# A change to a kernel

A Trainium2 kernel in raw Bass. Each change is traced through the code before it is run; then its result is given, and at the end why.

## The inputs

From the reference program:

~~~python
kernel_name = 'mk_gnn_preln_d4_gnn_r8_3bf275'
~~~

The reference program's inputs, by name, type and shape:

~~~text
x: float32 [6250, 64]
src: int32 [200000]
dst: int32 [200000]
edge_type_8: int32 [200000]
edge_weight: float32 [200000]
L0_gnn_w1: float32 [64, 64]
L0_gnn_b1: float32 [64]
L0_gnn_w2: float32 [64, 64]
L0_gnn_b2: float32 [64]
L1_gnn_W1: float32 [128, 64]
L1_gnn_b1: float32 [64]
L1_gnn_W2: float32 [64, 64]
L1_gnn_b2: float32 [64]
L2_gnn_W_self: float32 [64, 64]
L2_gnn_b_self: float32 [64]
L2_gnn_W_neigh: float32 [64, 64]
L2_gnn_b_neigh: float32 [64]
L3_gnn_basis1: float32 [4, 64, 64]
L3_gnn_comp1: float32 [8, 4]
L3_gnn_root1: float32 [64, 64]
L3_gnn_bias1: float32 [64]
L3_gnn_basis2: float32 [4, 64, 64]
L3_gnn_comp2: float32 [8, 4]
L3_gnn_root2: float32 [64, 64]
L3_gnn_bias2: float32 [64]
~~~

## The kernel

This version passes the check below. Parts that the changes do not touch are left out, as marked.

~~~python
import concourse.bass as bass
from concourse import mybir
from contextlib import ExitStack
N = 6250
E = 200000
D = 64
T = 8
NB = 4
P = 128
J = 50
NPAD = P * J
G = 4
# ... lines 13 to 18 left out
AW = D + T
JG = 10
NG = J // JG
# ... lines 22 to 24 left out
EPS = 1e-5
ROUND = 1.5 * 2.0 ** 23
def gnn_kernel(nc, x, src, dst, typ, wgt, dst_row, prev_row, typ_row,
# ... lines 28 to 34 left out
    AX = mybir.AxisListType
    tab = nc.dram_tensor("node_table", [NPAD, D], f32).ap()
# ... lines 37 to 41 left out
    with ExitStack() as ctx:
        def sb(name, shape, dt=f32):
            return ctx.enter_context(nc.sbuf_tensor(name, shape, dt))
        def sem(name):
            return ctx.enter_context(nc.semaphore(name))
# ... lines 47 to 52 left out
        xs = sb("xs", [P, J, D])
        hs = sb("hs", [P, J, D])
        ws = sb("ws", [P, J, D])
        es = sb("es", [P, J, D])
        rs = sb("rs", [P, J, D])
        ax = sb("ax", [P, J, AW])
        cnt = sb("cnt", [P, J, T])
        odeg = sb("odeg", [P, J])
        deg = sb("deg", [P, J])
        dmask = sb("dmask", [P, J])
        gcnf = sb("gcnf", [P, J])
        meanf = sb("meanf", [P, J])
        csum = sb("csum", [P, J])
        pre = sb("pre", [P, 1])
        st = [sb(f"st{n}", [P, J]) for n in range(3)]
# ... lines 68 to 71 left out
        dst_e, fa = part(es, 0), part(es, 1)
        fb, typ_e = part(rs, 0), part(rs, 1)
        row_d, row_p = part(ax, 0), part(ax, 1)
# ... lines 75 to 82 left out
        bd = {n: sb(f"bd_{n}", [P, P]) for n in ("g1", "g2", "ea", "eb", "sf", "ng", "r1", "r2")}
        bias = {n: sb(f"bias_{n}", [P, D]) for n in ("g1", "g2", "ea", "sf", "ng", "r1", "r2")}
        ew2 = sb("ew2", [D, D])
        eb2 = sb("eb2", [D, 1])
        wz = [sb(f"wz{n}", [P, 2, T * D]) for n in range(2)]
# ... lines 88 to 100 left out
        tsl = sb("tsl", [P, 2, JG * D])
        cuts = [K * G * AW, 2 * SC, 2 * SC, 2 * SC, 2 * SC]
        shared = sb("shared", [P, max(sum(cuts), 2 * 5 * T * D)])
        at = [sum(cuts[:n]) for n in range(len(cuts))]
# ... lines 105 to 107 left out
        ysl = shared[:, 0:2 * 5 * T * D].rearrange("p (b j n) -> p b j n", b=2, j=5)
# ... lines 109 to 113 left out
        def bank(n, w=512):
            return ps[:, 512 * n:512 * n + w]
        def wide(n):
            return ps[:, 1024 * n:1024 * n + JG * D]
        s_edge = sem("edges_loaded")
        s_x = sem("x_loaded")
# ... lines 120 to 133 left out
        s_tabrdy = sem("table_values_ready")
        s_tab = sem("table_written")
        s_tot = sem("partition_totals_ready")
        s_pre = sem("partition_prefix_summed")
# ... lines 138 to 144 stand in the diff
        s_turn = sem("rows_transposed")
        s_scan = sem("superchunks_scanned")
        s_back = sem("scans_transposed_back")
        s_evac = sem("scan_rows_evacuated")
# ... lines 149 to 159 left out
        s_lin = sem("node_features_ready")
        s_lt = sem("node_groups_transposed")
        s_lc = sem("node_transposes_copied")
# ... lines 163 to 173 stand in the diff
        s_go_pe = sem("products_begun")
        s_fin = sem("result_ready")
        s_out = sem("result_written")
        MLP = 1
        NPASS = 5
        idx_tab = [src_i, src_i, src_i, srct_i, srct_i]
# ... lines 180 to 189 stand in the diff
        def steps(eng, count, per, body, lag=0):
            for i in range(PEEL):
                for k in range(per):
# ... lines 193 to 203 left out
        n_w = 2 * len(bd) + len(bias) + 2 + 6 + 1
        block = ctx.enter_context(nc.Block())
        @block.sync
        def _(sp):
            sp.dma_start(src_i[:, 0:NCH], src).then_inc(s_edge, 16)
            sp.dma_start(xs[:, :, :], x.rearrange("(p j) d -> p j d", j=J)).then_inc(s_x, 16)
            sp.dma_start(row_d.bitcast(i32), dst_row).then_inc(s_row, 16)
            sp.dma_start(row_p.bitcast(i32), prev_row).then_inc(s_row, 16)
            sp.dma_start(row_t.bitcast(i32), typ_row).then_inc(s_row, 16)
            sp.dma_start(dst_e.bitcast(i32), dst).then_inc(s_row, 16)
            sp.dma_start(typ_e.bitcast(i32), typ).then_inc(s_row, 16)
            sp.wait_ge(s_flag, 1)
            pad = K * SC // P
            for row_dram, row in ((keep_d, keep_r), (typ_d, typ_r)):
                sp.dma_start(row_dram[0:EP].rearrange("(p m) -> p m", p=P), row).then_inc(s_rowd, 16)
                sp.dma_start(row_dram[EP:EP + K * SC].rearrange("(p m) -> p m", p=P), row[:, 0:pad]
                             ).then_inc(s_rowd, 16)
            sp.wait_ge(s_zs, 1)
            for n, (w, b) in {"g1": (gcn_w1, gcn_b1), "g2": (gcn_w2, gcn_b2),
                              "ea": (edge_w1[0:D, :], edge_b1), "eb": (edge_w1[D:2 * D, :], None),
                              "sf": (self_wT, self_b), "ng": (neigh_wT, neigh_b),
                              "r1": (root1, bias1), "r2": (root2, bias2)}.items():
                sp.dma_start(bd[n][0:D, 0:D], w).then_inc(s_w, 16)
                sp.dma_start(bd[n][D:P, D:P], w).then_inc(s_w, 16)
                if b is not None:
                    sp.dma_start(bias[n][:, :], b[None, :].to_broadcast([P, D])).then_inc(s_w, 16)
            sp.dma_start(ew2[:, :], edge_w2).then_inc(s_w, 16)
            sp.dma_start(eb2[:, :], edge_b2[:, None]).then_inc(s_w, 16)
            for n, (ba, co) in enumerate(((basis1, comp1), (basis2, comp2))):
                for h in range(2):
                    sp.dma_start(bas[n][D * h:D * h + D, :, :], ba.rearrange("b i o -> i b o")).then_inc(s_w, 16)
# ... lines 235 to 249 stand in the diff
                             ).then_inc(s_keep[k], 16)
                if q == MLP:
                    sp.dma_start(axe[:, k, :, :],
                                 spread[bass.ds(s * SC, SC), :].rearrange("(p g) d -> p g d", g=G)
                                 ).then_inc(s_axe[k], 16)
                    sp.dma_start(typb[D:AW, k, :], typ_d[bass.ds(s * SC, SC)][None, :].to_broadcast([T, SC])
                                 ).then_inc(s_axe[k], 16)
            def edge_pass(q):
                if q == MLP:
                    sp.wait_ge(s_scat, 16 * J)
                for k in range(K):
                    since(sp, s_keep[k], 16 * KEEPF * q)
                    loads(q, k, k)
                def step(s, i, k, live):
                    sp.wait_ge(s_evac, q * NS + s + 1)
                    sp.dma_start(scans[bass.ds(s * SC, SC), :].rearrange("(p g) d -> p g d", g=G),
# ... lines 266 to 289 stand in the diff
            for b in bd.values():
                nc.gpsimd.memset(b[:, :], 0.0)
            for w in wz:
# ... lines 293 to 303 left out
            nc.gpsimd.memset(lower[:, :], 0.0).then_inc(s_const, 1)
            pool.wait_ge(s_const, 1)
            nc.gpsimd.affine_select(out=ident[:, :], in_=ident[:, :], compare_op=ALU.not_equal, fill=1.0,
# ... lines 307 to 316 stand in the diff
                def step(s, i, k, live):
                    pool.wait_ge(s_idx, q * IDXF + s + 1)
                    since(pool, s_turn, q * NS + s - (K - 1))
                    pool.sem_inc(s_go_pool, 1)
                    for g in range(G):
                        nc.gpsimd.indirect_dma_start(gat[:, k, g, :], None, table[:, :],
                                                     bass.IndirectOffsetOnAxis(ap=idx[:, k, g:g + 1], axis=0)
# ... lines 324 to 326 left out
                    pool.wait_ge(s_dump[k], 16 * NI * (q + 1))
                if q == 0:
                    pool.wait_ge(s_endi, 1)
# ... lines 330 to 340 stand in the diff
                edge_pass(q)
        @block.scalar
        def _(act):
            act.wait_ge(s_zs, 1)
            for z in range(zero_parts):
# ... lines 346 to 369 stand in the diff
                    if q == MLP and live(0):
                        act.wait_ge(s_hsum, s + 1)
                        nc.scalar.activation(hsm[0:D, k % 2, :], hsm[0:D, k % 2, :], ACT.Relu).then_inc(s_relu, 1)
                    if q == MLP and live(1):
                        b = (k - 1) % 2
                        act.wait_ge(s_mlp, s)
                        since(act, s_scan, q * NS + s - 2)
                        nc.scalar.activation(zed[0:D, b, :], bank(6)[0:D, :], ACT.Relu,
                                             bias=eb2[:, 0:1]).then_inc(s_zed, 1)
                        act.wait_ge(s_wsum, s)
                        nc.scalar.copy(inv_s[:, bass.ds((s - 1) * G, G)], bank(7, G)).then_inc(s_wev, 1)
                    if live(lag):
                        i1, k1 = lagged(i, k, lag)
                        act.wait_ge(s_back, q * NS + s - lag + 1)
                        since(act, s_dump[k1], 16 * (q * NI + i1))
# ... lines 385 to 457 stand in the diff
                link(v.tensor_scalar(q, q, ROUND, None, ALU.subtract))
                link(v.scalar_tensor_tensor(out=r, in0=q, scalar=-float(J), in1=f, op0=ALU.mult, op1=ALU.add))
# ... lines 460 to 465 stand in the diff
            link(v.tensor_copy(hi_s[:, :], fb))
            v.scalar_tensor_tensor(out=srct_i[:, 0:NCH], in0=fa, scalar=float(T), in1=typ_e.bitcast(i32),
                                   op0=ALU.mult, op1=ALU.add)
            link(v.memset(odeg[:, :], 0.0))
            dve.wait_ge(s_const, 2)
            def count_sources(s, i, k, live):
                if live(0):
                    b = k % 2
                    since(dve, s_hist, s - 1)
                    for rows_, ids, vals, w in ((oh[:, b, :, :], iota_hi, hi_s, P), (ol[:, b, :, :], iota_lo, lo_s, J)):
                        last = v.tensor_tensor(rows_, ids[:, :, :],
                                               vals[:, bass.ds(s * HB, HB)].unsqueeze(1).to_broadcast([P, w, HB]),
                                               ALU.is_equal)
                    last.then_inc(s_oh, 1)
                if live(1):
                    dve.wait_ge(s_hist, s)
                    since(dve, s_histr, s - 1)
# ... lines 483 to 492 stand in the diff
            link(v.tensor_copy(fa, dst_e.bitcast(i32)))
            split(fa, fb, fa)
            v.tensor_copy(hi_s[:, :], fb)
            link(v.scalar_tensor_tensor(out=lo_s[:, :], in0=fa, scalar=float(T), in1=typ_e.bitcast(i32),
                                        op0=ALU.mult, op1=ALU.add))
# ... lines 498 to 500 left out
            link(v.tensor_tensor(bd["ea"][:, :], bd["ea"][:, :], bd["eb"][:, :], ALU.subtract))
            for n in range(2):
                for b in range(NB):
                    last = v.tensor_tensor(wprod[:, :, b, :], bas[n][:, b, :].unsqueeze(1).to_broadcast([P, T, D]),
                                           com[n][:, :, b:b + 1].to_broadcast([P, T, D]), ALU.mult)
                link(last)
                for h in range(2):
                    half = slice(D * h, D * h + D)
                    last = v.tensor_reduce(out=wz[n][half, h, :].rearrange("p (t o) -> p t o", t=T),
                                           in_=wprod[half, :, :, :].rearrange("p t b o -> p t o b"),
                                           axis=AX.X, op=ALU.add)
                link(last)
            def edge_pass(q):
# ... lines 514 to 517 left out
                def step(s, i, k, live):
                    b = k % 2
                    if live(0):
                        dve.wait_ge(s_gat[k], 16 * G * (q * NI + i + 1))
                        v.tensor_copy(idx[:, k, :], idx_tab[q][:, bass.ds((s + K) * G, G)]).then_inc(s_idx, 1)
                        if scale is not None:
                            v.tensor_tensor(gat[:, k, :, :], gat[:, k, :, :],
                                            scale[:, bass.ds(s * G, G)].unsqueeze(2).to_broadcast([P, G, D]),
                                            ALU.mult).then_inc(s_scl, 1)
                    if q == 0 and live(0):
                        since(dve, s_cc, s - 1)
                        v.tensor_tensor(oh[:, b, :, 0:G], iota_hi[:, :, 0:G],
                                        hi_s[:, bass.ds(s * G, G)].unsqueeze(1).to_broadcast([P, P, G]),
                                        ALU.is_equal)
                        v.tensor_tensor(olt[:, b, :, :], iota_lt[:, :, :],
                                        lo_s[:, bass.ds(s * G, G)].unsqueeze(1).to_broadcast([P, J * T, G]),
                                        ALU.is_equal).then_inc(s_coh, 1)
                    if q == MLP and live(0):
                        dve.wait_ge(s_turn, q * NS + s + 1)
                        dve.wait_ge(s_keep[k], 16 * (q * KEEPF + i + 1))
                        since(dve, s_fil, s)
                        v.tensor_tensor_scan(fil[0:AW, b, :], keep[:, k, :], bank(4 + b)[0:AW, :],
                                             fil[0:AW, 1 - b, SC - 1:SC], ALU.mult, ALU.add).then_inc(s_fil, 1)
                        dve.wait_ge(s_fil, s + 1)
                        since(dve, s_mlp, s - 1)
                        v.tensor_tensor(hsm[0:D, b, :], bank(b)[0:D, :], fil[0:D, b, :], ALU.add).then_inc(s_hsum, 1)
                        dve.wait_ge(s_axe[k], 32 * (i + 1))
                        since(dve, s_wsum, s - 1)
                        v.scalar_tensor_tensor(out=tpr[D:AW, b, :], in0=typb[D:AW, k, :], scalar=typc[D:AW, 0:1],
                                               in1=fil[D:AW, b, :], op0=ALU.is_equal, op1=ALU.mult
                                               ).then_inc(s_tpr, 1)
                    if q == 0 and live(1):
                        dve.wait_ge(s_cc, s)
                        since(dve, s_ccr, s - 1)
                        c = cnt[:, :, :].rearrange("p j t -> p (j t)")
                        v.tensor_tensor(c, c, bank(4 + (1 - b), J * T), ALU.add).then_inc(s_ccr, 1)
                    if live(1):
# ... lines 555 to 558 left out
                        else:
                            dve.wait_ge(s_turn, q * NS + s)
                            dve.wait_ge(s_keep[k1], 16 * (q * KEEPF + i1 + 1))
                            values, op = bank(1 - b)[0:D, :], ALU.add
                        since(dve, s_scan, q * NS + s - 1)
                        since(dve, s_back, q * NS + s - 2)
# ... lines 565 to 572 stand in the diff
            v.tensor_tensor_scan(csum[:, :], ones[:, :], deg[:, :], 0.0, ALU.mult, ALU.add).then_inc(s_tot, 1)
            link(v.tensor_scalar(dmask[:, :], deg[:, :], 1.0, None, ALU.min))
            dve.wait_ge(s_pre, 1)
            link(v.tensor_copy(pre[:, :], bank(6, 1)))
            link(v.tensor_scalar(csum[:, :], csum[:, :], pre[:, 0:1], None, ALU.add))
            v.tensor_scalar(end_i[:, :], csum[:, :], -1.0, 0.0, ALU.add, ALU.max).then_inc(s_endi, 1)
            link(v.tensor_tensor(st[2][:, :], csum[:, :], deg[:, :], ALU.subtract))
# ... lines 580 to 640 stand in the diff
            def count_sources(s, i, k, live):
                b = k % 2
                pe.wait_ge(s_oh, s + 1)
                since(pe, s_histr, s - 1)
                for c in range(HB):
                    last = nc.tensor.matmul(bank(b, J), oh[:, b, :, c], ol[:, b, :, c],
# ... lines 647 to 690 stand in the diff
                scaled = sum(w is not None for w in wgt_tab[:q])
                def by_edge(a, g):
                    return a.rearrange("d (p g) -> d g p", g=G)[:, g, :]
                def step(s, i, k, live):
                    b = k % 2
                    if live(0):
# ... lines 697 to 700 left out
                        if mlp:
                            since(pe, s_hsum, s - 1)
                        else:
                            since(pe, s_scan, q * NS + s - 1)
                        pe.sem_inc(s_go_pe, 1)
                        for g in range(G):
                            last = nc.tensor.transpose(by_edge(bank(b)[0:D, :], g), gat[:, k, g, :], ident[:, :])
                        if mlp:
                            pe.wait_ge(s_axe[k], 32 * (i + 1))
                            since(pe, s_tpr, s - 1)
                            pe.sem_inc(s_go_pe, 1)
                            for g in range(G):
                                last = nc.tensor.transpose(by_edge(bank(4 + b)[0:AW, :], g), axe[:, k, g, :],
                                                           ident[:, :])
                        last.then_inc(s_turn, 1)
                    if q == 0 and live(0):
                        pe.wait_ge(s_coh, s + 1)
                        since(pe, s_ccr, s - 1)
                        for g in range(G):
                            last = nc.tensor.matmul(bank(4 + b, J * T), oh[:, b, :, g], olt[:, b, :, g],
                                                    start=(g == 0), stop=(g == G - 1))
                        last.then_inc(s_cc, 1)
                    if mlp and live(1):
                        pe.wait_ge(s_relu, s)
                        since(pe, s_zed, s - 1)
                        pe.sem_inc(s_go_pe, 1)
                        nc.tensor.matmul(bank(6)[0:D, :], ew2[:, :], hsm[0:D, 1 - b, :],
                                         start=True, stop=True).then_inc(s_mlp, 1)
                        pe.wait_ge(s_tpr, s)
                        since(pe, s_wev, s - 1)
                        for g in range(G):
                            last = nc.tensor.matmul(bank(7)[:, g:g + 1], by_edge(tpr[D:AW, 1 - b, :], g),
                                                    ones[D:AW, 0:1], start=True, stop=True)
                        last.then_inc(s_wsum, 1)
                    if live(lag):
                        b1 = (k - lag) % 2
                        pe.wait_ge(s_scan, q * NS + s - lag + 1)
                        since(pe, s_evac, q * NS + s - lag - 1)
                        pe.sem_inc(s_go_pe, 1)
                        for g in range(G):
                            last = nc.tensor.transpose(bank(2 + b1)[:, g * D:g * D + D],
                                                       by_edge(scn[:, b1, :], g), ident[0:D, 0:D])
                        last.then_inc(s_back, 1)
                steps(pe, NI, K, step, lag)
# ... lines 745 to 771 stand in the diff
    import concourse.bacc as _bacc
    from concourse import mybir as _mybir
    from concourse.bass_utils import run_bass_kernel_spmd as _run
# ... lines 775 to 782 left out
    before = _np.concatenate([_np.full(1, -1, dst.dtype), dst[:-1]])
    x = _np.concatenate([a["x"], _np.zeros((NPAD - N, D), a["x"].dtype)])
    data = [
        ("x", x), ("src", by_superchunk(src)), ("dst", by_superchunk(dst)), ("typ", by_superchunk(typ)),
        ("wgt", by_superchunk(pad(a["edge_weight"], 0))),
        ("dst_row", dst.reshape(P, NCH)), ("prev_row", before.reshape(P, NCH)), ("typ_row", typ.reshape(P, NCH)),
# ... lines 789 to 797 left out
    for name, value in data:
        arrays[f"in_{name}"] = _np.ascontiguousarray(value)
        args.append(nc.dram_tensor(f"in_{name}", value.shape, _mybir.dt.from_np(value.dtype), kind="ExternalInput").ap())
    out = nc.dram_tensor("out_0", (N, D), _mybir.dt.float32, kind="ExternalOutput").ap()
# ... lines 802 to 804 left out
~~~

## The check

Each version is built for the chip and then run in the instruction-level simulator with its race detector on. The run must end, and the outputs must be finite and agree with the reference within bounds. A version can fail by a data race, a semaphore race, a deadlock, NaN or inf, wrong values, a read of memory that it has not written, or a refusal by the build. The simulator fills memory that was never written with NaN and refuses most reads of bytes that still belong to an earlier tile.

## Change 1, to the kernel above

~~~diff
--- before.py
+++ after.py
@@ -138,7 +138,7 @@
         s_endi = sem("end_index_ready")
         s_sprd = sem("spread_rows_ready")
         s_scat = sem("spread_rows_scattered")
-        s_ends = sem("end_rows_gathered")
+        s_ends = [sem(f"end_rows_gathered{g}") for g in range(NG)]
         s_idx = sem("index_slots_filled")
         s_gat = [sem(f"rows_gathered{k}") for k in range(K)]
         s_scl = sem("rows_scaled")
@@ -163,11 +163,12 @@
         s_lm = sem("node_groups_multiplied")
         s_le = sem("node_products_read")
         s_ym = sem("typed_columns_multiplied")
-        s_yv = sem("typed_columns_read_by_vector")
-        s_ya = sem("typed_columns_read_by_scalar")
+        s_ya = sem("typed_columns_read")
         s_yd = [sem(f"typed_rows_written{k}") for k in range(2)]
         s_sq = sem("sqrt_input_ready")
         s_rt = sem("sqrt_done")
+        s_mean = sem("means_of_x_ready")
+        s_cen = sem("x_centred_and_squared")
         s_gi = sem("gelu_input_ready")
         s_go = sem("gelu_done")
         s_go_pool = sem("gathers_begun")
@@ -180,10 +181,39 @@
         wgt_tab = [None, None, wgt_s, inv_s, inv_s]
         IDXF = NS + K
         KEEPF = NI + 1
-        LIN = ["g1", "g2", "ea", "eb", "sf", "ng", "y0", "r1", "y1", "r2"]
-        HY = J // 2
-        def plain_before(n):
-            return sum(not m.startswith("y") for m in LIN[:n])
+        ORDER_T, ORDER_M = [], []
+        for t in range(NG + 2):
+            for name, g in (("g2", t - 1), ("ab", t - 2), ("g1", t)):
+                if 0 <= g < NG:
+                    ORDER_T.append((name, g))
+                    ORDER_M += [("ea", g), ("eb", g)] if name == "ab" else [(name, g)]
+        ORDER_T += [("sf", g) for g in range(NG)]
+        ORDER_M += [("sf", g) for g in range(NG)]
+        for t in range(NG + 1):
+            if t > 0:
+                ORDER_T.append(("y0", t - 1))
+            if t < NG:
+                ORDER_T.append(("ng", t))
+                ORDER_M.append(("ng", t))
+            if t > 0:
+                ORDER_M.append(("y0", t - 1))
+        for name in ("r1", "y1", "r2"):
+            ORDER_T += [(name, g) for g in range(NG)]
+            ORDER_M += [(name, g) for g in range(NG)]
+        BY_VECTOR = [key for key in ORDER_T if key[0] != "g2"]
+        PLAIN = [key for key in ORDER_M if key[0] not in ("y0", "y1")]
+        def product_slot(key):
+            return 3 if key[0] in ("ng", "r1", "r2") else 2 + PLAIN.index(key) % 2
+        def slot_read(key):
+            before = [n for n, other in enumerate(PLAIN[:PLAIN.index(key)]) if product_slot(other) == product_slot(key)]
+            return before[-1] + 1 if before else 0
+        def features_used(c):
+            if c < 2:
+                return 0
+            name, g = ORDER_T[c - 2]
+            return ORDER_M.index(("eb" if name == "ab" else name, g)) + 1
+        def plain_until(name):
+            return max(n for n, key in enumerate(PLAIN) if key[0] == name) + 1
         def since(eng, semaphore, value):
             if not isinstance(value, int) or value > 0:
                 eng.wait_ge(semaphore, value)
@@ -235,15 +265,16 @@
                 sp.dma_start(com[n][:, :, :], co[None, :, :].to_broadcast([P, T, NB])).then_inc(s_w, 16)
             sp.dma_start(wgt_s[:, :], wgt).then_inc(s_w, 16)
             sp.wait_ge(s_rowd, 64)
-            def table(q, rows):
-                sp.wait_ge(s_tabrdy, q + 1)
-                sp.dma_start(tab.rearrange("(p j) d -> p j d", j=J), rows[:, :, :]).then_inc(s_tab, 16)
+            def table(q, rows, parts):
+                for g in range(parts):
+                    c = slice(g * J // parts, (g + 1) * J // parts)
+                    sp.wait_ge(s_tabrdy, 1 + (q - 1) * NG + g + 1 if q else 1)
+                    sp.dma_start(tab.rearrange("(p j) d -> p j d", j=J)[:, c, :], rows[:, c, :]).then_inc(s_tab, 16)
             def typed_table(m):
                 rows = ytab.rearrange("(p j t) d -> p j (t d)", j=J, t=T)
                 for y in range(J // 5):
                     c = 5 * y + 5
-                    sp.wait_ge(s_yv, m * HY + (c + 1) // 2)
-                    sp.wait_ge(s_ya, m * HY + c // 2)
+                    sp.wait_ge(s_ya, m * J + c)
                     sp.dma_start(rows[:, 5 * y:c, :], ysl[:, y % 2, :, :]).then_inc(s_yd[y % 2], 16)
             def loads(q, s, k):
                 sp.dma_start(keep[:, k, :], keep_d[bass.ds(s * SC, SC)][None, :].to_broadcast([AW, SC])
@@ -266,24 +297,26 @@
                                  dmp[:, k, :, :]).then_inc(s_dump[k], 16)
                     loads(q, s + K, k)
                 steps(sp, NI, K, step)
-            table(0, ws)
+            table(0, ws, 1)
             edge_pass(0)
-            table(1, ws)
+            table(1, ws, NG)
             edge_pass(1)
             for k in range(K):
                 sp.wait_ge(s_axe[k], 32 * KEEPF)
-            table(2, hs)
+            table(2, hs, NG)
             edge_pass(2)
             typed_table(0)
             edge_pass(3)
             typed_table(1)
             edge_pass(4)
-            sp.wait_ge(s_fin, 1)
-            sp.dma_start(out.rearrange("(p j) d -> p j d", j=J), ws[0:N // J, :, :]).then_inc(s_out, 16)
+            for g in range(NG):
+                c = slice(g * JG, g * JG + JG)
+                sp.wait_ge(s_fin, g + 1)
+                sp.dma_start(out.rearrange("(p j) d -> p j d", j=J)[:, c, :], ws[0:N // J, c, :]).then_inc(s_out, 16)
             for k in range(K):
                 sp.wait_ge(s_dump[k], 16 * NI * NPASS)
                 sp.wait_ge(s_keep[k], 16 * KEEPF * NPASS)
-            sp.wait_ge(s_out, 16)
+            sp.wait_ge(s_out, 16 * NG)
         @block.gpsimd
         def _(pool):
             nc.gpsimd.memset(zero[:, :], 0.0)
@@ -307,10 +340,15 @@
                                     base=0, pattern=[[-1, P]], channel_multiplier=1)
             nc.gpsimd.affine_select(out=lower[:, :], in_=lower[:, :], compare_op=ALU.is_ge, fill=1.0,
                                     base=0, pattern=[[-1, P]], channel_multiplier=1).then_inc(s_const, 1)
+            pool.wait_ge(s_mean, 1)
+            nc.gpsimd.tensor_tensor(hs[:, :, :], xs[:, :, :], st[2][:, :].unsqueeze(2).to_broadcast([P, J, D]),
+                                    ALU.subtract).then_inc(s_cen, 1)
+            pool.wait_ge(s_cen, 1)
+            nc.gpsimd.tensor_tensor(ws[:, :, :], hs[:, :, :], hs[:, :, :], ALU.mult).then_inc(s_cen, 1)
             def edge_pass(q):
                 table = tab if q < 3 else ytab
                 if q < 3:
-                    pool.wait_ge(s_tab, 16 * (q + 1))
+                    pool.wait_ge(s_tab, 16 * (1 + q * NG))
                 else:
                     for y in range(2):
                         pool.wait_ge(s_yd[y], 16 * NG * (q - 2))
@@ -330,11 +368,12 @@
                 for j in range(J):
                     nc.gpsimd.indirect_dma_start(es[:, j, :], None, scans[:, :],
                                                  bass.IndirectOffsetOnAxis(ap=end_i[:, j:j + 1], axis=0)
-                                                 ).then_inc(s_ends, 16)
+                                                 ).then_inc(s_ends[j // JG], 16)
             edge_pass(0)
-            pool.wait_ge(s_sprd, 1)
             pool.wait_ge(s_zero, 16 * zero_parts)
             for j in range(J):
+                if j % JG == 0:
+                    pool.wait_ge(s_sprd, j // JG + 1)
                 nc.gpsimd.indirect_dma_start(spread[:, :], bass.IndirectOffsetOnAxis(ap=start_i[:, j:j + 1], axis=0),
                                              ax[:, j, :], None).then_inc(s_scat, 16)
             for q in range(1, NPASS):
@@ -346,24 +385,24 @@
                 r = min(zero_per, zero_rows - z * zero_per)
                 act.dma_start(spread[z * zero_per:z * zero_per + r, :].rearrange("(p r) d -> p (r d)", p=P),
                               zero[:, 0:r // P * AW]).then_inc(s_zero, 16)
-            def root(n):
-                act.wait_ge(s_sq, n + 1)
-                nc.scalar.activation(st[1][:, :], st[0][:, :], ACT.Sqrt).then_inc(s_rt, 1)
-            def keep_transposed(c):
+            roots = [0]
+            def root(c=slice(0, J)):
+                roots[0] += 1
+                act.wait_ge(s_sq, roots[0])
+                nc.scalar.activation(st[1][:, c], st[0][:, c], ACT.Sqrt).then_inc(s_rt, 1)
+            def keep_transposed(name, g):
+                c = ORDER_T.index((name, g))
                 act.wait_ge(s_lt, c + 1)
-                since(act, s_lm, c - 1)
+                since(act, s_lm, features_used(c))
                 nc.scalar.copy(tsl[:, c % 2, :], wide(c % 2)).then_inc(s_lc, 1)
-            def product(n):
-                for g in range(NG):
-                    keep_transposed(n * NG + g)
-            def typed(n, m):
-                for g in range(NG):
-                    keep_transposed(n * NG + g)
-                    for j in range(g * JG + 1, g * JG + JG, 2):
-                        act.wait_ge(s_ym, m * J + j + 1)
-                        y = j // 5
-                        since(act, s_yd[y % 2], 16 * (m * NG + y // 2))
-                        nc.scalar.copy(ysl[:, y % 2, j % 5, :], bank(4 + j % 4)).then_inc(s_ya, 1)
+            def typed(m, g):
+                for j in range(g * JG, g * JG + JG):
+                    act.wait_ge(s_ym, m * J + j + 1)
+                    y = j // 5
+                    since(act, s_yd[y % 2], 16 * (m * NG + y // 2))
+                    nc.scalar.copy(ysl[:, y % 2, j % 5, :], bank(4 + j % 2)).then_inc(s_ya, 1)
+            def group(g):
+                return slice(g * JG, g * JG + JG)
             def edge_pass(q):
                 lag = 2 if q == MLP else 1
                 def step(s, i, k, live):
@@ -385,73 +424,87 @@
                         nc.scalar.copy(dmp[:, k1, :, :].rearrange("p g d -> p (g d)"),
                                        bank(2 + k1 % 2, G * D)).then_inc(s_evac, 1)
                 steps(act, NI, K, step, lag)
-            root(0)
-            root(1)
+            root()
+            root()
             act.wait_ge(s_w, 16 * n_w)
             edge_pass(0)
-            root(2)
-            product(0)
-            act.wait_ge(s_gi, 1)
-            nc.scalar.activation(hs[:, :, :], hs[:, :, :], ACT.Gelu).then_inc(s_go, 1)
-            product(1)
-            root(3)
-            product(2)
-            product(3)
+            root()
+            for t in range(NG + 2):
+                if 0 <= t - 1 < NG:
+                    keep_transposed("g2", t - 1)
+                if 0 <= t - 2 < NG:
+                    keep_transposed("ab", t - 2)
+                if 0 <= t - 1 < NG:
+                    root(group(t - 1))
+                if t < NG:
+                    keep_transposed("g1", t)
+                    act.wait_ge(s_gi, t + 1)
+                    nc.scalar.activation(hs[:, group(t), :], hs[:, group(t), :], ACT.Gelu).then_inc(s_go, 1)
             edge_pass(1)
-            root(4)
-            product(4)
+            for g in range(NG):
+                root(group(g))
+            for g in range(NG):
+                keep_transposed("sf", g)
             edge_pass(2)
-            product(5)
-            root(5)
-            typed(6, 0)
-            product(7)
+            for t in range(NG + 1):
+                if t > 0:
+                    keep_transposed("y0", t - 1)
+                if t < NG:
+                    keep_transposed("ng", t)
+                    root(group(t))
+                if t > 0:
+                    typed(0, t - 1)
+            for g in range(NG):
+                keep_transposed("r1", g)
             edge_pass(3)
-            typed(8, 1)
-            product(9)
+            for g in range(NG):
+                keep_transposed("y1", g)
+                typed(1, g)
+            for g in range(NG):
+                keep_transposed("r2", g)
             edge_pass(4)
             act.wait_ge(s_zero, 16 * zero_parts)
         @block.vector
         def _(dve):
             v = nc.vector
-            chained, roots, lins = [0], [0], [0]
+            chained, roots = [0], [0]
             def link(ins):
                 chained[0] += 1
                 ins.then_inc(s_v, 1)
                 dve.wait_ge(s_v, chained[0])
-            def rsqrt(result, made):
+            def root_input(made):
                 made.then_inc(s_sq, 1)
+            def rsqrt(result, c=slice(0, J)):
                 roots[0] += 1
                 dve.wait_ge(s_rt, roots[0])
-                link(v.reciprocal(result, st[1][:, :]))
-            def cols(a, w=D):
-                return a.unsqueeze(2).to_broadcast([P, J, w])
+                link(v.reciprocal(result, st[1][:, c]))
+            def cols(a, w=J):
+                return a.unsqueeze(2).to_broadcast([P, w, D])
             def rows(a, n=J):
                 return a[:, :].unsqueeze(1).to_broadcast([P, n, D])
-            def layernorm(last):
-                link(v.tensor_reduce(out=st[0][:, :], in_=xs[:, :, :], axis=AX.X, op=ALU.add))
-                link(v.tensor_scalar(st[2][:, :], st[0][:, :], 1.0 / D, None, ALU.mult))
-                link(v.tensor_tensor(hs[:, :, :], xs[:, :, :], cols(st[2][:, :]), ALU.subtract))
-                link(v.tensor_tensor(ws[:, :, :], hs[:, :, :], hs[:, :, :], ALU.mult))
-                link(v.tensor_reduce(out=st[0][:, :], in_=ws[:, :, :], axis=AX.X, op=ALU.add))
-                rsqrt(st[2][:, :], v.tensor_scalar(st[0][:, :], st[0][:, :], 1.0 / D, EPS, ALU.mult, ALU.add))
-                last(v.scalar_tensor_tensor(out=hs[:, :, :], in0=hs[:, :, :], scalar=0.0,
-                                            in1=cols(st[2][:, :]), op0=ALU.max, op1=ALU.mult))
-            def features(ins):
-                ins.then_inc(s_lin, 1)
-            def product(n, write, first=None):
+            def group(g):
+                return slice(g * JG, g * JG + JG)
+            def centre(c):
+                link(v.tensor_reduce(out=st[0][:, c], in_=xs[:, c, :], axis=AX.X, op=ALU.add))
+                link(v.tensor_scalar(st[2][:, c], st[0][:, c], 1.0 / D, None, ALU.mult))
+                link(v.tensor_tensor(hs[:, c, :], xs[:, c, :], cols(st[2][:, c], JG), ALU.subtract))
+                link(v.tensor_tensor(ws[:, c, :], hs[:, c, :], hs[:, c, :], ALU.mult))
+                link(v.tensor_reduce(out=st[0][:, c], in_=ws[:, c, :], axis=AX.X, op=ALU.add))
+                root_input(v.tensor_scalar(st[0][:, c], st[0][:, c], 1.0 / D, EPS, ALU.mult, ALU.add))
+            def norm(c):
+                rsqrt(st[2][:, c], c)
+                return v.scalar_tensor_tensor(out=hs[:, c, :], in0=hs[:, c, :], scalar=0.0,
+                                              in1=cols(st[2][:, c], JG), op0=ALU.max, op1=ALU.mult)
+            def product(name, g, write):
+                key = (name, g)
+                dve.wait_ge(s_lm, ORDER_M.index(key) + 1)
+                write(group(g), wide(product_slot(key)).rearrange("p (j d) -> p j d", d=D)).then_inc(s_le, 1)
+            def products(name, write):
                 for g in range(NG):
-                    o = plain_before(n) * NG + g
-                    dve.wait_ge(s_lm, n * NG + g + 1)
-                    write(slice(g * JG, g * JG + JG), wide(2 + o % 2).rearrange("p (j d) -> p j d", d=D)
-                          ).then_inc(s_le, 1)
-                dve.wait_ge(s_le, (plain_before(n) + 1) * NG)
-            def typed(n, m):
-                for g in range(NG):
-                    for j in range(g * JG, g * JG + JG, 2):
-                        dve.wait_ge(s_ym, m * J + j + 1)
-                        y = j // 5
-                        since(dve, s_yd[y % 2], 16 * (m * NG + y // 2))
-                        v.tensor_copy(ysl[:, y % 2, j % 5, :], bank(4 + j % 4)).then_inc(s_yv, 1)
+                    product(name, g, write)
+                dve.wait_ge(s_le, plain_until(name))
+            def end_rows(q, g):
+                dve.wait_ge(s_ends[g], 16 * JG * (q + 1))
             def split(f, q, r):
                 link(v.tensor_scalar(q, f, 1.0 / J, -(J - 1) / (2.0 * J), ALU.mult, ALU.add))
                 link(v.tensor_scalar(q, q, ROUND, None, ALU.add))
@@ -460,6 +513,9 @@
             dve.wait_ge(s_row, 80)
             v.tensor_tensor(keep_r, row_d.bitcast(i32), row_p.bitcast(i32), ALU.is_equal)
             v.tensor_copy(typ_r, row_t.bitcast(i32)).then_inc(s_flag, 1)
+            dve.wait_ge(s_x, 16)
+            link(v.tensor_reduce(out=st[0][:, :], in_=xs[:, :, :], axis=AX.X, op=ALU.add))
+            v.tensor_scalar(st[2][:, :], st[0][:, :], 1.0 / D, None, ALU.mult).then_inc(s_mean, 1)
             dve.wait_ge(s_edge, 16)
             link(v.tensor_copy(fa, src_i[:, 0:NCH]))
             split(fa, fb, lo_s[:, :])
@@ -483,10 +539,15 @@
                     v.tensor_tensor(odeg[:, :], odeg[:, :], bank((k - 1) % 2, J), ALU.add).then_inc(s_histr, 1)
             steps(dve, NHB // 2, 2, count_sources, 1)
             dve.wait_ge(s_histr, NHB)
-            rsqrt(odeg[:, :], v.tensor_scalar(st[0][:, :], odeg[:, :], 1.0, None, ALU.max))
-            dve.wait_ge(s_x, 16)
-            layernorm(link)
-            v.tensor_tensor(ws[:, :, :], hs[:, :, :], cols(odeg[:, :]), ALU.mult).then_inc(s_tabrdy, 1)
+            dve.wait_ge(s_cen, 2)
+            link(v.tensor_reduce(out=st[0][:, :], in_=ws[:, :, :], axis=AX.X, op=ALU.add))
+            root_input(v.tensor_scalar(st[0][:, :], st[0][:, :], 1.0 / D, EPS, ALU.mult, ALU.add))
+            rsqrt(st[2][:, :])
+            root_input(v.tensor_scalar(st[0][:, :], odeg[:, :], 1.0, None, ALU.max))
+            rsqrt(odeg[:, :])
+            link(v.tensor_tensor(odeg[:, :], odeg[:, :], st[2][:, :], ALU.mult))
+            v.scalar_tensor_tensor(out=ws[:, :, :], in0=hs[:, :, :], scalar=0.0, in1=cols(odeg[:, :]),
+                                   op0=ALU.max, op1=ALU.mult).then_inc(s_tabrdy, 1)
             def fill_index(q):
                 v.tensor_copy(idx[:, :, :].rearrange("p k g -> p (k g)"), idx_tab[q][:, 0:K * G]).then_inc(s_idx, K)
             fill_index(0)
@@ -565,8 +626,6 @@
                         v.tensor_tensor_scan(scn[:, 1 - b, :], keep[0:D, k1, :], values,
                                              scn[:, b, SC - 1:SC], ALU.mult, op).then_inc(s_scan, 1)
                 steps(dve, NI, K, step, 1)
-            def pass_ends(q):
-                dve.wait_ge(s_ends, 16 * J * (q + 1))
             edge_pass(0)
             dve.wait_ge(s_ccr, NS)
             link(v.tensor_reduce(out=deg[:, :], in_=cnt[:, :, :], axis=AX.X, op=ALU.add))
@@ -580,61 +639,83 @@
             link(v.tensor_tensor(st[2][:, :], st[2][:, :], nid[:, :], ALU.subtract))
             link(v.tensor_tensor(st[2][:, :], st[2][:, :], dmask[:, :], ALU.mult))
             link(v.tensor_tensor(start_i[:, :], st[2][:, :], nid[:, :], ALU.add))
-            rsqrt(gcnf[:, :], v.tensor_scalar(st[0][:, :], deg[:, :], 1.0, None, ALU.max))
+            root_input(v.tensor_scalar(st[0][:, :], deg[:, :], 1.0, None, ALU.max))
+            rsqrt(gcnf[:, :])
             link(v.tensor_tensor(gcnf[:, :], gcnf[:, :], dmask[:, :], ALU.mult))
             link(v.reciprocal(meanf[:, :], st[0][:, :]))
             link(v.tensor_tensor(meanf[:, :], meanf[:, :], dmask[:, :], ALU.mult))
             link(v.tensor_scalar(cnt[:, :, :], cnt[:, :, :], 1.0, None, ALU.max))
             link(v.reciprocal(ax[:, :, D:AW], cnt[:, :, :]))
             link(v.tensor_tensor(xs[:, :, :], xs[:, :, :], rows(bias["g2"]), ALU.add))
-            pass_ends(0)
-            features(v.tensor_tensor(ws[:, :, :], es[:, :, :], cols(gcnf[:, :]), ALU.mult))
-            product(0, lambda c, o: v.tensor_tensor(hs[:, c, :], o, rows(bias["g1"], JG), ALU.add))
-            dve.sem_inc(s_gi, 1)
-            dve.wait_ge(s_go, 1)
-            dve.sem_inc(s_lin, 1)
-            product(1, lambda c, o: v.tensor_tensor(xs[:, c, :], o, xs[:, c, :], ALU.add))
-            layernorm(features)
-            product(2, lambda c, o: v.tensor_tensor(ax[:, c, 0:D], o, rows(bias["ea"], JG), ALU.add))
-            dve.sem_inc(s_sprd, 1)
-            dve.sem_inc(s_lin, 1)
-            product(3, lambda c, o: v.tensor_copy(ws[:, c, :], o))
-            dve.sem_inc(s_tabrdy, 1)
+            for t in range(NG + 2):
+                if 0 <= t - 2 < NG:
+                    norm(group(t - 2)).then_inc(s_lin, 1)
+                if 0 <= t - 1 < NG:
+                    c = group(t - 1)
+                    product("g2", t - 1, lambda c, o: v.tensor_tensor(xs[:, c, :], o, xs[:, c, :], ALU.add))
+                    dve.wait_ge(s_le, PLAIN.index(("g2", t - 1)) + 1)
+                    centre(c)
+                if 0 <= t - 2 < NG:
+                    product("ea", t - 2, lambda c, o: v.tensor_tensor(ax[:, c, 0:D], o, rows(bias["ea"], JG), ALU.add))
+                    product("eb", t - 2, lambda c, o: v.tensor_copy(ws[:, c, :], o))
+                    dve.wait_ge(s_le, PLAIN.index(("eb", t - 2)) + 1)
+                    dve.sem_inc(s_sprd, 1)
+                    dve.sem_inc(s_tabrdy, 1)
+                if t < NG:
+                    c = group(t)
+                    end_rows(0, t)
+                    v.tensor_tensor(ws[:, c, :], es[:, c, :], cols(gcnf[:, c], JG), ALU.mult).then_inc(s_lin, 1)
+                    product("g1", t, lambda c, o: v.tensor_tensor(hs[:, c, :], o, rows(bias["g1"], JG), ALU.add))
+                    dve.wait_ge(s_le, PLAIN.index(("g1", t)) + 1)
+                    dve.sem_inc(s_gi, 1)
             fill_index(1)
             edge_pass(1)
-            pass_ends(1)
-            link(v.tensor_tensor(es[:, :, :], es[:, :, :], cols(dmask[:, :]), ALU.mult))
-            link(v.tensor_tensor(xs[:, :, :], xs[:, :, :], es[:, :, :], ALU.add))
-            layernorm(lambda ins: ins.then_inc(s_tabrdy, 1))
+            for t in range(NG + 1):
+                if t > 0:
+                    norm(group(t - 1)).then_inc(s_tabrdy, 1)
+                if t < NG:
+                    c = group(t)
+                    end_rows(1, t)
+                    link(v.tensor_tensor(es[:, c, :], es[:, c, :], cols(dmask[:, c], JG), ALU.mult))
+                    link(v.tensor_tensor(xs[:, c, :], xs[:, c, :], es[:, c, :], ALU.add))
+                    centre(c)
             fill_index(2)
-            dve.wait_ge(s_tabrdy, 3)
-            dve.sem_inc(s_lin, 1)
-            product(4, lambda c, o: v.tensor_tensor(rs[:, c, :], o, rows(bias["sf"], JG), ALU.add))
+            dve.wait_ge(s_tabrdy, 1 + 2 * NG)
+            dve.sem_inc(s_lin, NG)
+            products("sf", lambda c, o: v.tensor_tensor(rs[:, c, :], o, rows(bias["sf"], JG), ALU.add))
             link(v.tensor_tensor(xs[:, :, :], xs[:, :, :], rs[:, :, :], ALU.add))
             link(v.tensor_tensor(xs[:, :, :], xs[:, :, :], rows(bias["ng"]), ALU.add))
             edge_pass(2)
-            pass_ends(2)
-            features(v.tensor_tensor(ws[:, :, :], es[:, :, :], cols(meanf[:, :]), ALU.mult))
-            product(5, lambda c, o: v.tensor_tensor(xs[:, c, :], o, xs[:, c, :], ALU.add))
-            layernorm(features)
-            typed(6, 0)
+            for t in range(NG + 1):
+                if t > 0:
+                    norm(group(t - 1)).then_inc(s_lin, 1)
+                if t < NG:
+                    c = group(t)
+                    end_rows(2, t)
+                    v.tensor_tensor(ws[:, c, :], es[:, c, :], cols(meanf[:, c], JG), ALU.mult).then_inc(s_lin, 1)
+                    product("ng", t, lambda c, o: v.tensor_tensor(xs[:, c, :], o, xs[:, c, :], ALU.add))
+                    dve.wait_ge(s_le, PLAIN.index(("ng", t)) + 1)
+                    centre(c)
             fill_index(3)
-            dve.sem_inc(s_lin, 1)
-            product(7, lambda c, o: v.tensor_tensor(rs[:, c, :], o, rows(bias["r1"], JG), ALU.add))
+            dve.sem_inc(s_lin, NG)
+            products("r1", lambda c, o: v.tensor_tensor(rs[:, c, :], o, rows(bias["r1"], JG), ALU.add))
             edge_pass(3)
-            pass_ends(3)
-            link(v.tensor_tensor(es[:, :, :], es[:, :, :], cols(dmask[:, :]), ALU.mult))
-            link(v.tensor_tensor(es[:, :, :], es[:, :, :], rs[:, :, :], ALU.add))
-            features(v.tensor_scalar(hs[:, :, :], es[:, :, :], 0.0, None, ALU.max))
-            typed(8, 1)
+            for t in range(NG):
+                c = group(t)
+                end_rows(3, t)
+                link(v.tensor_tensor(es[:, c, :], es[:, c, :], cols(dmask[:, c], JG), ALU.mult))
+                link(v.tensor_tensor(es[:, c, :], es[:, c, :], rs[:, c, :], ALU.add))
+                v.tensor_scalar(hs[:, c, :], es[:, c, :], 0.0, None, ALU.max).then_inc(s_lin, 1)
             fill_index(4)
-            dve.sem_inc(s_lin, 1)
-            product(9, lambda c, o: v.tensor_tensor(rs[:, c, :], o, rows(bias["r2"], JG), ALU.add))
+            dve.sem_inc(s_lin, NG)
+            products("r2", lambda c, o: v.tensor_tensor(rs[:, c, :], o, rows(bias["r2"], JG), ALU.add))
             link(v.tensor_tensor(xs[:, :, :], xs[:, :, :], rs[:, :, :], ALU.add))
             edge_pass(4)
-            pass_ends(4)
-            link(v.tensor_tensor(es[:, :, :], es[:, :, :], cols(dmask[:, :]), ALU.mult))
-            v.tensor_tensor(ws[:, :, :], es[:, :, :], xs[:, :, :], ALU.add).then_inc(s_fin, 1)
+            for t in range(NG):
+                c = group(t)
+                end_rows(4, t)
+                link(v.tensor_tensor(es[:, c, :], es[:, c, :], cols(dmask[:, c], JG), ALU.mult))
+                v.tensor_tensor(ws[:, c, :], es[:, c, :], xs[:, c, :], ALU.add).then_inc(s_fin, 1)
         @block.tensor
         def _(pe):
             pe.wait_ge(s_const, 2)
@@ -647,44 +728,45 @@
                                             start=(c == 0), stop=(c == HB - 1))
                 last.then_inc(s_hist, 1)
             steps(pe, NHB // 2, 2, count_sources)
-            def transpose_group(rows, n, g):
-                c = n * NG + g
+            def turn(name, g, rows):
+                key = (name, g)
+                c = ORDER_T.index(key)
+                if name == "g2":
+                    pe.wait_ge(s_go, g + 1)
+                else:
+                    pe.wait_ge(s_lin, BY_VECTOR.index(key) + 1)
                 since(pe, s_lc, c - 1)
                 for q in range(JG // 2):
                     last = nc.tensor.transpose(wide(c % 2)[:, q * P:q * P + P],
                                                rows[:, g * JG + 2 * q:g * JG + 2 * q + 2, :].rearrange("p j d -> p (j d)"),
                                                ident[:, :])
                 last.then_inc(s_lt, 1)
-            def product(n, rows):
-                w = bd[LIN[n]]
-                pe.wait_ge(s_lin, n + 1)
-                for g in range(NG + 1):
-                    if g < NG:
-                        transpose_group(rows, n, g)
-                    if g > 0:
-                        c = n * NG + g - 1
-                        o = plain_before(n) * NG + g - 1
-                        pe.wait_ge(s_lc, c + 1)
-                        since(pe, s_le, o - 1)
-                        for q in range(JG // 2):
-                            last = nc.tensor.matmul(wide(2 + o % 2)[:, q * P:q * P + P],
-                                                    tsl[:, c % 2, q * P:q * P + P], w[:, :], start=True, stop=True)
-                        last.then_inc(s_lm, 1)
-            def typed(n, m, rows):
-                pe.wait_ge(s_lin, n + 1)
+            def multiply(name, g, features=None):
+                key = (name, g)
+                c = ORDER_T.index((features or name, g))
+                pe.wait_ge(s_lc, c + 1)
+                since(pe, s_le, slot_read(key))
+                for q in range(JG // 2):
+                    last = nc.tensor.matmul(wide(product_slot(key))[:, q * P:q * P + P],
+                                            tsl[:, c % 2, q * P:q * P + P], bd[name][:, :], start=True, stop=True)
+                last.then_inc(s_lm, 1)
+            def products(name, rows):
+                turn(name, 0, rows)
                 for g in range(NG):
-                    c = n * NG + g
-                    transpose_group(rows, n, g)
-                    pe.wait_ge(s_lc, c + 1)
-                    for j in range(g * JG, g * JG + JG):
-                        if j >= 4:
-                            pe.wait_ge(s_yv if j % 2 == 0 else s_ya, m * HY + (j - 4) // 2 + 1)
-                        q = (j - g * JG) // 2
-                        last = nc.tensor.matmul(bank(4 + j % 4), tsl[:, c % 2, q * P:q * P + P],
-                                                wz[m][:, j % 2, :], start=True, stop=True)
-                        last.then_inc(s_ym, 1)
-                    pe.wait_ge(s_ym, m * J + g * JG + JG)
-                    pe.sem_inc(s_lm, 1)
+                    if g + 1 < NG:
+                        turn(name, g + 1, rows)
+                    multiply(name, g)
+            def typed(m, g):
+                c = ORDER_T.index((f"y{m}", g))
+                pe.wait_ge(s_lc, c + 1)
+                for j in range(g * JG, g * JG + JG):
+                    since(pe, s_ya, m * J + j - 1)
+                    q = (j - g * JG) // 2
+                    last = nc.tensor.matmul(bank(4 + j % 2), tsl[:, c % 2, q * P:q * P + P],
+                                            wz[m][:, j % 2, :], start=True, stop=True)
+                    last.then_inc(s_ym, 1)
+                pe.wait_ge(s_ym, m * J + g * JG + JG)
+                pe.sem_inc(s_lm, 1)
             def edge_pass(q):
                 mlp = q == MLP
                 lag = 2 if mlp else 1
@@ -745,27 +827,42 @@
             edge_pass(0)
             pe.wait_ge(s_tot, 1)
             nc.tensor.matmul(bank(6, 1), lower[:, :], csum[:, J - 1:J], start=True, stop=True).then_inc(s_pre, 1)
-            product(0, ws)
-            product(1, hs)
-            product(2, hs)
-            product(3, hs)
-            pe.wait_ge(s_le, NG * plain_before(4))
+            for t in range(NG + 2):
+                if 0 <= t - 1 < NG:
+                    turn("g2", t - 1, hs)
+                if 0 <= t - 2 < NG:
+                    turn("ab", t - 2, hs)
+                if 0 <= t - 1 < NG:
+                    multiply("g2", t - 1)
+                if 0 <= t - 2 < NG:
+                    multiply("ea", t - 2, "ab")
+                    multiply("eb", t - 2, "ab")
+                if t < NG:
+                    turn("g1", t, ws)
+                    multiply("g1", t)
+            pe.wait_ge(s_le, plain_until("eb"))
             edge_pass(1)
-            product(4, hs)
-            pe.wait_ge(s_le, NG * plain_before(5))
+            products("sf", hs)
+            pe.wait_ge(s_le, plain_until("sf"))
             edge_pass(2)
-            product(5, ws)
-            typed(6, 0, hs)
-            pe.wait_ge(s_yv, HY)
-            pe.wait_ge(s_ya, HY)
-            product(7, hs)
-            pe.wait_ge(s_le, NG * plain_before(8))
+            for t in range(NG + 1):
+                if t > 0:
+                    turn("y0", t - 1, hs)
+                if t < NG:
+                    turn("ng", t, ws)
+                    multiply("ng", t)
+                if t > 0:
+                    typed(0, t - 1)
+            products("r1", hs)
+            pe.wait_ge(s_le, plain_until("r1"))
+            pe.wait_ge(s_ya, J)
             edge_pass(3)
-            typed(8, 1, hs)
-            pe.wait_ge(s_yv, 2 * HY)
-            pe.wait_ge(s_ya, 2 * HY)
-            product(9, hs)
-            pe.wait_ge(s_le, NG * plain_before(10))
+            for g in range(NG):
+                turn("y1", g, hs)
+                typed(1, g)
+            products("r2", hs)
+            pe.wait_ge(s_le, plain_until("r2"))
+            pe.wait_ge(s_ya, 2 * J)
             edge_pass(4)
 def kernel(**inputs):
     import numpy as _np
~~~

### Trace

1. Hunks in order.
 - Semaphores: `s_ends` becomes NG = 5 semaphores; `s_yv` goes; `s_mean` and `s_cen` are new.
 - Tables: `ORDER_T`, `ORDER_M`, `BY_VECTOR`, `PLAIN`, `product_slot`, `slot_read`, `features_used` replace `LIN`.
 - Sync: `table` is written in 5 column parts; `typed_table` waits on `s_ya` only; the output goes in 5 parts.
 - Pool: centring of x moves here (`hs`, `ws`); `s_tab` threshold changes; scatters wait on `s_sprd` per group.
 - ScalarE: grouped roots and Gelu; it does all typed copies (banks 4, 5).
 - VectorE: grouped `centre`/`norm`, new product order, typed copies removed, `s_lin` raised per group.
 - TensorE: `turn`/`multiply`/`typed` per group in the new orders.

2. First layernorm. VectorE writes `st[2]` with `.then_inc(s_mean, 1)`. Pool waits for it, writes `hs`, waits `s_cen` 1, writes `ws`. VectorE waits `s_cen` 2 before reducing `ws` and overwriting `st[2]`. The Pool self-wait is what the Trainium skill's GPSIMD page asks for where cores differ, and it also covers this same-core read. The roots alternate: `st[0]` is rewritten only after `s_rt` reaches 1 and the reciprocal is linked. Whether left-out lines place `hi_s`, `keep_r` or `wprod` inside `hs` or `ws` cannot be judged.

3. Table counts. Part g of q=1 waits 1+g+1, so 2..6; q=2 waits 7..11. VectorE raises 1, then 5, then 5. Pool waits `16 * (1 + q * NG)`: 16, 96, 176, all full totals. The counts agree.

4. Can the pipeline after pass 0 deadlock? At t=0 ORDER_T has g1(0); at t=1 g2(0), g1(1); at t=2 g2(1), ab(0), g1(2); at t=6 only ab(4). TensorE turns g2, ab, then g1, and multiplies g2, ea, eb, g1; ScalarE copies in that transpose order. VectorE at t=2 runs norm(0), then g2(1), centre(1), ea(0), eb(0), g1(2). norm(0) needs the root ScalarE issued at t=1 after centre(0). g2(1) needs `multiply("g2",1)`, which follows turn ab(0), which needs norm(0), already done. Gelu(2) waits for g1(2). At t=6 only ab(4) remains. Each edge points backwards, so no cycle appears here.

5. Buffers in that pipeline. eb(t-2) overwrites `ws` that turn g1(t-2) read; VectorE waits on `s_lm` of a later matmul, and the Trainium skill's TensorE page states matmuls complete in program order. centre(t-1) overwrites `hs` after g2(t-1) was multiplied, so its turn is done. `BY_VECTOR` is ab(t-2), g1(t) per trip, matching the VectorE issue order of `s_lin`. Products alternate between wide(2) (banks 4, 5) and wide(3) (banks 6, 7), and `slot_read` counts the earlier reader in the same PLAIN order VectorE uses. No conflict remains there.

6. End rows and scatters. Each `s_ends[g]` gets 10 gathers of 16 per pass, waited as `16 * JG * (q + 1)`: 160, then 320, up to 800. `s_sprd` is raised after the wait on `s_le` for eb(g), so the `ax` group is written first. This is sound.

7. Stage after pass 2. ORDER_T runs ng(0), y0(0), ng(1), ..., y0(3), ng(4), y0(4). TensorE turns y0(t-1), then ng(t), and multiplies ng(t) before typed(0,t-1). ng uses banks 6, 7; typed uses 4, 5; turns use 0 to 3. ScalarE does root(t) before typed(0,t-1), and norm(t) comes at t+1. `ysl` waits use y//2 per slot, 5 writes per slot per table, which is what Pool expects as `16 * NG * (q - 2)`. These hold.

8. What did the removed VectorE `typed(6, 0)` carry? Its waits on `s_ym` could only be met after TensorE had consumed `hs`, hence after the layernorm's `s_lin` increment had landed. The new end of the stage reads: `norm(group(t - 1)).then_inc(s_lin, 1)` at t=5, then `fill_index(3)`, then `dve.sem_inc(s_lin, NG)`. Nothing waits between them; `fill_index` waits for nothing.

9. Is `sem_inc` ordered behind the norm's completion? The Trainium skill's PSUM page says a sequencer-only instruction, semaphore operations included, waits only for earlier instructions to be dispatched, not completed. The kernel treats it so elsewhere: `dve.wait_ge(s_le, ...)` precedes `dve.sem_inc(s_gi, 1)`, `dve.wait_ge(s_tabrdy, 1 + 2 * NG)` precedes the sf increment, and `pe.wait_ge(s_ym, ...)` precedes `pe.sem_inc(s_lm, 1)`. The r1 increment alone of this pair of stages lacks such a wait.

10. Numbers. `s_lin` gets 10 increments from ab and g1, 5 for sf, then 10 for ng and y0, total 25. y0(4) is the 25th, so `turn("y0", 4, hs)` waits for 25. Before norm(4) completes the value is 24. The `sem_inc` of 5 can take it to 29 while norm(4) is still queued or writing `hs` columns 40 to 49. The wait for 25 is then met by the wrong increment. norm(4) covers 640 elements per partition, so the window is real, and TensorE would read `hs` too early.

11. Does some other wait keep TensorE back? `turn` for y0(4) also waits `s_lc`, which concerns earlier PSUM slots (the copy of y0(3)), not norm(4). So `s_lin` is the only guard. Nothing closes the suspicion.

12. The same shape recurs after pass 3: `v.tensor_scalar(hs[:, c, :], ...).then_inc(s_lin, 1)` for group 4, `fill_index(4)`, then `dve.sem_inc(s_lin, NG)`. y1(4) waits for 25 + 5 + 5 = 35; the value can jump from 34 to 39 early. The removed `typed(8, 1)` held that order before. The `s_fin` output parts, by contrast, use only attached increments and close.

13. Weighing: counts, banks and dependency order hold on the printed lines. The fault is the unordered sequencer increment on `s_lin`, met first at the r1 stage after pass 2. A wait for 25 can be met by either of two increments. The stale read of `hs` is the consequence, so the semaphore race is forecast ahead of the data race. Remaining doubt is whether the checker treats increments from one engine as ordered.

Verdict before the run: it fails with a semaphore race (chance of passing: 17 in 100).

### Result

The version failed with a semaphore race.

~~~text
SemaphoreRace: PE (I-6885) waits for semaphore $158 node_features_ready >= 25, which can be met by DVE (I-4981) (incremented it to 25) and also by DVE (I-4983) (incremented it to 30): on hardware the wait may pass after either.
~~~

## Trying a fix

Steps 8 to 12 found it: `turn("y0", 4, hs)` is the PE wait for 25, DVE I-4981 is norm(4) raising `s_lin` to 25, and I-4983 is `dve.sem_inc(s_lin, NG)` raising it to 30. Step 12 names the y1 twin at 35, mended here too.

~~~diff
--- before.py
+++ after.py
@@ -698,4 +698,5 @@
                     centre(c)
             fill_index(3)
+            dve.wait_ge(s_lin, BY_VECTOR.index(("y0", NG - 1)) + 1)
             dve.sem_inc(s_lin, NG)
             products("r1", lambda c, o: v.tensor_tensor(rs[:, c, :], o, rows(bias["r1"], JG), ALU.add))
@@ -708,4 +709,5 @@
                 v.tensor_scalar(hs[:, c, :], es[:, c, :], 0.0, None, ALU.max).then_inc(s_lin, 1)
             fill_index(4)
+            dve.wait_ge(s_lin, BY_VECTOR.index(("y1", NG - 1)) + 1)
             dve.sem_inc(s_lin, NG)
             products("r2", lambda c, o: v.tensor_tensor(rs[:, c, :], o, rows(bias["r2"], JG), ALU.add))
~~~

VectorE now waits for `s_lin` 25 and 35 before adding NG, so each extra increment is ordered after all that the TensorE wait counts. Both totals come from increments VectorE has already issued, so no cycle arises, and no count changes. What remains is a second fault hidden by the first, perhaps between attached and sequencer increments of `s_lm`, or in a buffer placed by left-out lines. Chance of passing: 84 in 100.

The patched version passed the check.

The run confirms that the two waits close the reported race and that no further fault shows in the simulator; the patched version was not run on a chip. The patch cures the fault. It gives up only issuing each bulk increment while the last `hs` group is still being written, and keeps the grouped pipeline. No run tested the second wait alone, so its need rests on the code.

## Why change 1 failed

The rule that decides the case is the checker's, in the message: an increment that a wait does not count, but that can also meet it, must be ordered after that wait, or after the increments that the wait counts. Here the bare increment to 30 was ordered after neither the TensorE wait for 25 nor the increment to 25. The Trainium skill's PSUM page gives the hardware side: a sequencer semaphore operation waits for dispatch, not completion.

Before the change, the `s_ym` waits of `typed(6, 0)` and `typed(8, 1)` protected these lines, since they follow TensorE's use of the features.

By that page a run on the chip could give wrong values, since TensorE could transpose stale `hs`; not run.

The trace in hindsight. The trace forecast the semaphore race rightly, and steps 8, 10 and 12 decided it.

Step 1 says that `table` is written in 5 column parts; `table(0, ws, 1)` writes it in one, which the counts of step 3 allow for.

Step 9 is wrong that "The r1 increment alone of this pair of stages lacks such a wait": the r2 increment lacks one too, as step 12 finds.

Step 10 overstates one thing: "TensorE would read `hs` too early" should be could. Before y0(4), TensorE runs typed(0,3), whose last product waits for `s_ya` 38. That takes eight ScalarE copies issued after root(4), while norm(4) needs only a reciprocal and one more instruction. So norm(4) may well finish first, but nothing orders it.

The message settles step 13's doubt: an attached increment and a later bare `sem_inc` of one engine are not taken as ordered here. The patched version passed, so the overlaps that step 2 left open produced no failure in the check.

To carry over. When a change removes a block of waits between an increment attached to an engine instruction and a bare `sem_inc` on the same semaphore, check each wait elsewhere that counts the attached increment but not the bare one. If the bare one can also meet that wait, as in the message, it must still be ordered after that wait, or after all the increments that the wait counts. Program order on the one engine does not give this, because the sequencer's increment waits only for dispatch.
